# A change to a kernel

A Trainium2 kernel in raw Bass. Each change is traced through the code before it is run; then its result is given, and at the end why.

## The inputs

From the reference program:

~~~python
kernel_name = 'mk_gnn_ffn_d2_gnn_r8_e9f0b8'
~~~

The reference program's inputs, by name, type and shape:

~~~text
x: float32 [6250, 256]
src: int32 [100000]
dst: int32 [100000]
edge_weight: float32 [100000]
L0_gnn_W1: float32 [256, 256]
L0_gnn_al1: float32 [2, 128]
L0_gnn_ar1: float32 [2, 128]
L0_gnn_b1: float32 [2, 128]
L0_gnn_W2: float32 [256, 256]
L0_gnn_al2: float32 [1, 256]
L0_gnn_ar2: float32 [1, 256]
L0_gnn_b2: float32 [1, 256]
L0_ffn_Wg: float32 [256, 8]
L0_ffn_bg: float32 [8]
L0_ffn_W1: float32 [8, 256, 512]
L0_ffn_b1: float32 [8, 512]
L0_ffn_W2: float32 [8, 512, 256]
L0_ffn_b2: float32 [8, 256]
L1_gnn_W1: float32 [256, 256]
L1_gnn_b1: float32 [256]
L1_gnn_W2: float32 [256, 256]
L1_gnn_b2: float32 [256]
L1_gnn_gamma: float32 [256]
L1_gnn_beta: float32 [256]
L1_ffn_Wr: float32 [256, 8]
L1_ffn_br: float32 [8]
L1_ffn_W1: float32 [8, 256, 512]
L1_ffn_b1: float32 [8, 512]
L1_ffn_W2: float32 [8, 512, 256]
L1_ffn_b2: float32 [8, 256]
L1_ffn_gamma: float32 [256]
L1_ffn_beta: float32 [256]
~~~

## The kernel

This version passes the check below. Parts that the changes do not touch are left out, as marked.

~~~python
import concourse.bass as bass
from concourse import mybir
from contextlib import ExitStack
F32 = mybir.dt.float32
BF16 = mybir.dt.bfloat16
I32 = mybir.dt.int32
I16 = mybir.dt.int16
ALU = mybir.AluOpType
ACT = mybir.ActivationFunctionType
AX = mybir.AxisListType
N, D, E = 6250, 256, 100000
HALVES = D // 128
TILE, GROUP_TILES, WIN = 128, 8, 80
GE = TILE * GROUP_TILES
GROUPS = -(-E // GE)
EP = GROUPS * GE
# ... lines 17 to 23 left out
UNROLL = 8
# ... lines 25 to 61 left out
    def sb(self, name, shape, dt=F32):
        return self.ctx.enter_context(self.nc.sbuf_tensor(f"{self.name}_{name}", shape, dt))
# ... lines 64 to 75 left out
def plan_steps(nc, io, keep, dram):
    with Phase(nc, "plan") as ph:
        per = GROUP_TILES
        dst = ph.sb("dst", [GROUPS, per, TILE + 2], I32)
        reset = ph.sb("reset", [GROUPS, per, TILE + 1])
        rr = ph.sb("rr", [GROUPS, 2, 2, per])
        dsti = ph.sb("dsti", [128, TILES], I32)
        first = ph.sb("first", [128, GROUPS], I32)
        last = ph.sb("last", [128, GROUPS], I32)
        firstf = ph.sb("firstf", [128, GROUPS])
        span = ph.sb("span", [128, GROUPS], I32)
# ... lines 87 to 92 left out
        gidxi = ph.sb("gidxi", [128, GROUPS], I32)
        stepi = ph.sb("stepi", [128, 2], I32)
# ... lines 95 to 98 left out
        n0 = ph.sb("n0", [128, 2])
        n0i = ph.sb("n0i", [128, 2], I32)
        gi = ph.sb("gi", [128, 2], I32)
        nit = ph.sb("nit", [1, 1])
        niti = ph.sb("niti", [1, 2], I32)
        lane = ph.sb("lane", [128, 1], I32)
        lanef = ph.sb("lanef", [128, 1])
        winx = ph.sb("winx", [128, WIN], I32)
        nil = ph.sb("nil", [128, 10 * AGG_W])
        checked = NODE_TILES - LEAD
        due = ph.sb("due", [1, checked], I32)
# ... lines 110 to 112 left out
        unit = ph.sb("unit", [1, MAX_UNITS], I32)
        unitf, lead = ph.sb("unitf", [1, MAX_UNITS]), ph.sb("lead", [1, MAX_UNITS])
        tailf, begin = ph.sb("tailf", [1, MAX_UNITS]), ph.sb("begin", [1, 1])
        spare, spares = ph.sb("spare", [1, MAX_UNITS // 2, 2], I32), ph.sb("spares", [1, MAX_UNITS])
        loaded, cols_in, iotas, made, stored, tabs, nils, agg_clear = (
            ph.sem(n) for n in ("loaded", "cols_in", "iotas", "made", "stored", "tabs", "nils", "agg_clear"))
# ... lines 119 to 122 left out
        def _(sp):
# ... lines 124 to 127 left out
            sp.dma_start(keep["src"][:, :], io["src_cols"]).then_inc(cols_in, 16)
            sp.dma_start(keep["ew"][:, :], io["ew_cols"]).then_inc(cols_in, 16)
            sp.wait_ge(made, 1)
            sp.dma_start(dram["n0"].rearrange("o (p c) -> (o p) c", c=2), n0i[0:half, :]).then_inc(stored, 16)
            sp.dma_start(dram["g"].rearrange("o (p c) -> (o p) c", c=2), gi[0:half, :]).then_inc(stored, 16)
            sp.dma_start(dram["n0f"].rearrange("o (p c) -> (o p) c", c=2), n0[0:half, :]).then_inc(stored, 16)
            sp.wait_ge(stored, 48)
            sp.dma_start(keep["n0tab"][:, 0:STEP_TAB], dram["n0"]).then_inc(tabs, 16)
# ... lines 136 to 138 left out
            sp.dma_start(dram["reset1"].rearrange("(p r) w -> p r w", p=GROUPS), reset[:, :, :]).then_inc(stored, 16)
            for h in range(2):
                sp.dma_start(dram["reset2"].rearrange("(p r h) w -> p r h w", p=GROUPS, h=2)[:, :, h, :], reset[:, :, :]) \
                  .then_inc(stored, 16)
            sp.dma_start(dram["rr"], rr[:, :, :, :].rearrange("p c h r -> p (c h r)")).then_inc(stored, 16)
            sp.wait_ge(stored, 112)
# ... lines 145 to 168 left out
        def _(dve):
# ... lines 170 to 220 left out
            dve.scalar_tensor_tensor(n0[:, :], sg[:, :], float(WIN), fg[:, :], ALU.mult, ALU.add)
            dve.drain()
            dve.tensor_scalar(n0[:, :], n0[:, :], float(NP), None, ALU.min)
            dve.drain()
            dve.tensor_copy(n0i[:, :], n0[:, :])
# ... lines 226 to 238 left out
            for c in range(2):
                for h in range(2):
                    dve.tensor_reduce(rr[:, c, h, :], reset[:, :, c:c + TILE], axis=AX.X, op=ALU.min)
# ... lines 242 to 250 left out
            dve.tensor_reduce(tail[:, 0:1], late[:, :], axis=AX.X, op=ALU.max)
# ... lines 252 to 281 left out
class SecondRows:
    def __init__(self, ph, io, keep, dram):
# ... lines 284 to 296 left out
        self.landed = [ph.sem(f"n_landed{k}") for k in range(2)]
# ... lines 298 to 301 left out
    def start_sp(self, sp):
# ... lines 303 to 306 left out
        for k in range(2):
            sp.sem_inc(self.landed[k], 32)
    def load(self, sp, v, k, row, stored, count):
        if stored is not None:
            sp.wait_ge(stored, count)
# ... lines 312 to 314 left out
        sp.dma_start(self.a[k][:, :], self.agg[bass.ds(row, TILE), :]).then_inc(self.agg_in[k], 16)
    def store(self, sp, v, k, row):
        sp.wait_ge(self.z_copied1, v + 2)
        sp.sem_inc(self.tick, 1)
        sp.dma_start(self.table[bass.ds(row, TILE), :], self.z[k][:, :]).then_inc(self.landed[k], 16)
        sp.dma_start(self.erd[bass.ds(row, TILE), :], self.z[k][:, D + 2:D + 3]).then_inc(self.landed[k], 16)
    def finish_sp(self, sp, turns):
        for k in range(2):
            sp.wait_ge(self.landed[k], turns[k] * 32 + 32)
# ... lines 324 to 336 left out
    def copy_out(self, act, v, k, turn):
        act.wait_ge(self.z_done1, v + 2)
        act.wait_ge(self.landed[k], turn * 32 + 32)
        act.activation(self.z[k][:, 0:D], self.psZ[:, 0:D], ACT.Copy)
        act.activation(self.z[k][:, D + 1:D + 3], self.psZ[:, D:D + 2], ACT.Copy).then_inc(self.z_copied1, 1)
# ... lines 342 to 362 left out
    def augment(self, dve):
# ... lines 364 to 368 left out
        for hf in range(HALVES):
            for a in range(2):
                dve.tensor_reduce(self.Waug[:, hf, D + a:D + a + 1], self.prod[:, hf, a, :], axis=AX.X, op=ALU.add)
# ... lines 372 to 382 left out
        dve.drain().then_inc(self.h_ready2, 1)
def edge_walk(nc, keep, dram, name, table, heads, nodes=None):
    H = heads
    HW = D // H + 1
    HS = HW + 2
    RW, AW = H * HS, H * HW
    ROWS, PT, CT1 = H * PAIR_TILES, PAIR_TILES, PAIR_TILES + 1
    ident = keep["ident"]
    er_line = dram["er2" if H == 2 else "er1"].rearrange("(o n) h -> o (n h)", o=1)
    agg = dram["agg"]
    with Phase(nc, name) as ph:
        Z = [ph.sb(f"rows{k}", [128, PT, RW]) for k in range(UNROLL // 2)]
        idx = [ph.sb(f"idx{k}", [128, GROUP_TILES], I32) for k in range(UNROLL)]
        LOCAL_AHEAD = 6
        dloc = [ph.sb(f"dloc{k}", [128, GROUP_TILES]) for k in range(UNROLL)]
        HOTS = 4 if H == 1 else UNROLL
        S = [ph.sb(f"whot{k}", [128, GROUP_TILES, WIN]) for k in range(HOTS)] if H == 1 else None
        CE = [ph.sb(f"carry{k}", [WIN, H]) for k in range(HOTS)]
        wsb = [ph.sb(f"window{k}", [WIN, AW]) for k in range(2)]
        P = [ph.ps(f"part{k}", [128, 512]) for k in range(2)]
        S0 = [ph.sb(f"hot{k}", [128, GROUP_TILES, WIN]) for k in range(HOTS)]
        work = ph.ps("work", [128, 512])
        winx = work[:, 0:WIN]
        INS = UNROLL // 2
        erB = [ph.sb(f"erB{k}", [128, 2, WIN, H]) for k in range(INS)]
        picked = ph.sb("picked", [128, GROUP_TILES, WIN])
        R = [ph.sb(f"reset{k}", [ROWS, TILE + 1]) for k in range(INS)]
# ... lines 410 to 420 left out
        rows_bank = ph.ps("row_scores", [128, 512])
        psT = rows_bank[0:ROWS, 0:TILE]
        psR = rows_bank[0:1, TILE:TILE + 2 * ROWS]
        psK = rows_bank[0:ROWS, TILE + 2 * ROWS:TILE + 2 * ROWS + 2]
        X0 = ROWS
        psC = ph.ps("cols", [128, 512])
        Cf = work[0:ROWS, WIN:WIN + TILE]
        Wp = work[:, WIN + TILE:WIN + TILE + H * CT1].rearrange("p (h t) -> p h t", h=H)
        er = ph.sb("er", [128, H, PT])
# ... lines 430 to 438 stand in the diff
            ph.sem(n) for n in ("idx_ready", "local_ready", "hot0_ready", "hot_ready", "scaled_ready", "done8", "win_ready2", "stored", "consts",
                                "pool_tick", "act_tick", "pe_tick", "dve_tick"))
        node = nodes(ph) if nodes else None
        block = ph.block()
        PAIRS = UNROLL // 2
        AHEAD = 3
        def row_of(eng, v):
            return eng.value_load(keep["seqtab"][0:1, bass.ds(v, 1)], min_val=0, max_val=NODE_ROWS - TILE)
        def pairs_left(eng):
# ... lines 448 to 452 left out
        def group(eng, s):
            return eng.value_load(keep["gtab"][0:1, bass.ds(s, 1)], min_val=0, max_val=GROUPS - 1)
        def first_node(eng, s):
            return eng.value_load(keep["n0tab"][0:1, bass.ds(s, 1)], min_val=0, max_val=NP)
        @block.sync
        def _(sp):
            def load(p, q):
                sp.wait_ge(inputs_used4, p + 1)
                sp.sem_inc(sp_tick, 1)
                for j in range(2):
                    g, n0 = group(sp, p * 2 + j), first_node(sp, p * 2 + j)
                    one = bass.ds(g, 1)
                    sp.dma_start(erB[q][:, j, :, :].rearrange("p n h -> p (n h)"),
                                 er_line[:, bass.ds(n0 * H, WIN * H)].to_broadcast([128, WIN * H])).then_inc(inputs[q], 16)
                    sp.dma_start(R[q][j * GROUP_TILES * H:(j + 1) * GROUP_TILES * H, :],
                                 dram[f"reset{H}"][bass.ds(g * (GROUP_TILES * H), GROUP_TILES * H), :]) \
# ... lines 469 to 478 left out
            with sp.Fori(0, n) as i:
                for m in range(1, PAIRS + 1):
                    p = i * PAIRS + m
                    if node:
                        node.load(sp, p, m % 2, row_of(sp, p), stored, i * (32 * PAIRS) + (32 * m - 16))
# ... lines 484 to 486 left out
            if node:
# ... lines 488 to 490 left out
                node.load(sp, u, 1, row_of(sp, u), stored, n * (16 * UNROLL) + 48)
                with sp.Fori(0, left) as i:
                    node.load(sp, i * 2 + (u + 1), 0, row_of(sp, i * 2 + (u + 1)), None, None)
                    node.store(sp, i * 2 + u, 1, row_of(sp, i * 2 + u))
                    node.load(sp, i * 2 + (u + 2), 1, row_of(sp, i * 2 + (u + 2)), None, None)
                    node.store(sp, i * 2 + (u + 1), 0, row_of(sp, i * 2 + (u + 1)))
                node.store(sp, left * 2 + u, 1, row_of(sp, left * 2 + u))
                node.finish_sp(sp, [left + (n * (PAIRS // 2) + 1)] * 2)
            for p in range(AHEAD):
                sp.wait_ge(inputs[(1 + p) % INS], n * LOADS + LOADS)
# ... lines 501 to 525 stand in the diff
                last = act.activation(dloc[k][:, :], keep["dst"][:, cols], ACT.Identity,
                                      bias=keep["minus_n0B"][:, bass.ds(s, 1)])
                last.then_inc(local_ready, 1)
            def exps(p, q):
                act.wait_ge(x_ready, p + 1)
                if H == 2:
                    act.activation(Wp[:, 0, :], Dd[:, 0, :], ACT.Exp, scale=-1.0)
                act.activation(W[q][:, :, :], Dd[:, :, :], ACT.Exp, scale=-1.0).then_inc(w_ready, 1)
                act.wait_ge(w_ready, p + 1)
                act.sem_inc(act_tick, 1)
            def scale(s, k, w):
                if H == 1:
                    act.wait_ge(hot0_ready, s + 1)
                    act.wait_ge(done8, s + (UNROLL + 1 - HOTS))
                for t in range(GROUP_TILES):
                    col = k % 2 * GROUP_TILES + t
                    if H == 1:
                        last = act.activation(S[k % HOTS][:, t, :], S0[k % HOTS][:, t, :], ACT.Copy, scale=w[:, 0, col:col + 1])
                    else:
                        row = Z[k // 2][:, col, HS:HS + HW]
# ... lines 546 to 554 stand in the diff
                act.wait_ge(win_ready2, s + 3)
                act.dma_start(agg[bass.ds(n0, WIN), 0:AW], wsb[k % 2][:, :]).then_inc(stored, 16)
                local(s + LOCAL_AHEAD, (k + LOCAL_AHEAD) % UNROLL)
            act.sem_inc(win_ready2, 2)
            act.sem_inc(scaled_ready, HOTS)
# ... lines 560 to 567 stand in the diff
            exps(0, 0)
            scale(0, 0, W[0])
            scale(1, 1, W[0])
            act.dma_start(agg[NODE_ROWS:NODE_ROWS + WIN, 0:AW], wsb[1][:, :]).then_inc(stored, 16)
            with act.Fori(0, n) as i:
                for m in range(PAIRS):
                    p = i * PAIRS + m
                    w = W[(m + 1) % 2]
                    exps(i * PAIRS + (m + 1), (m + 1) % 2)
                    scale(i * UNROLL + (2 * m + 2), (2 * m + 2) % UNROLL, w)
# ... lines 578 to 591 left out
                left = pairs_left(act)
                u = n * PAIRS + 1
                node.head(act, u, 1)
                node.copy_out(act, u, 1, n * (PAIRS // 2))
                with act.Fori(0, left) as i:
                    for k in range(2):
                        node.head(act, i * 2 + (u + 1 + k), k)
                        node.copy_out(act, i * 2 + (u + 1 + k), k, i + (n * (PAIRS // 2) + 1))
            act.wait_ge(stored, n * (16 * UNROLL) + 48)
            act.sem_inc(act_tick, 1)
# ... lines 602 to 607 stand in the diff
            def turn_el(p, b, turn):
                for j in range(2):
# ... lines 610 to 616 stand in the diff
                pe.transpose(psR[:, 0:ROWS], Fl[:, TILE - 1:TILE], ident[0:ROWS, 0:ROWS])
                pe.transpose(psR[:, ROWS:2 * ROWS], Bl[:, 0:1], ident[0:ROWS, 0:ROWS]).then_inc(ends_turned, 1)
            def turn_ins(p):
                pe.wait_ge(ins_ready, p + 1)
                pe.sem_inc(row_tick, 1)
                pe.matmul(psK[:, 0:1], ends[:, 0:PT, :].rearrange("o t h -> o (t h)"), ones[:, 0:1], start=True, stop=True)
                pe.matmul(psK[:, 1:2], begins[:, 1:CT1, :].rearrange("o t h -> o (t h)"), ones[:, 0:1],
                          start=True, stop=True).then_inc(ins_turned, 1)
            def columns(p):
                pe.wait_ge(max_ready, p + 1)
                pe.matmul(psC[:, X0:X0 + 2 * H], ones[:, :], row_ends[:, 0:2, :].rearrange("o c h -> o (c h)"), start=True, stop=True)
                pe.transpose(psC[:, 0:X0], M[:, :], ident[0:ROWS, 0:ROWS]).then_inc(cols, 1)
            def products(s, k, quarter):
                if quarter == 0:
                    pe.wait_ge(hot_ready, s + 1)
                    pe.wait_ge(win_ready2, s + 1)
                    pe.wait_ge(scaled_ready, s + (HOTS + 1))
# ... lines 634 to 636 left out
                for t in range(quarter * part, (quarter + 1) * part):
                    if t == GROUP_TILES - 1:
                        pe.wait_ge(win_ready2, s + 2)
                        for h in range(H):
                            cols = slice(h * HW, (h + 1) * HW)
                            pe.matmul(P[k % 2][0:1, cols], CE[k % HOTS][:, h:h + 1], wsb[1 - k % 2][:, cols],
# ... lines 643 to 646 left out
                    if t == GROUP_TILES - 1:
                        last.then_inc(done8, 1)
# ... lines 649 to 692 left out
        def _(dve):
            dve.memset(ones[:, :], 1.0)
            dve.sem_inc(inputs_used4, INS)
# ... lines 696 to 702 left out
            dve.drain().then_inc(consts, 1)
            if node:
                node.augment(dve)
            def hot(s, k):
                dve.wait_ge(local_ready, s + 1)
                if H == 1:
                    dve.wait_ge(scaled_ready, s + 1)
                else:
                    dve.wait_ge(done8, s + 1)
                wide = [128, GROUP_TILES, WIN]
                dve.tensor_tensor(S0[k % HOTS][:, :, :], winx.unsqueeze(1).to_broadcast(wide),
                                  dloc[k][:, :].unsqueeze(2).to_broadcast(wide), ALU.is_equal).then_inc(hot0_ready, 1)
            def targets(q, j, k):
                wide = [128, GROUP_TILES, WIN]
                for h in range(H):
                    dve.tensor_tensor(picked[:, :, :], S0[k % HOTS][:, :, :], erB[q][:, j, :, h].unsqueeze(1).to_broadcast(wide), ALU.mult)
                    dve.drain()
# ... lines 720 to 726 stand in the diff
                dve.tensor_copy(ends[:, 0, :], ends[:, PT, :])
                dve.drain().then_inc(ends_ready, 1)
            def carries(p, q):
                dve.wait_ge(ends_turned, p + 1)
                turned = psR[:, :].rearrange("o (c t h) -> o c h t", c=2, h=H)
                reset = rr[q][:, :, :, :, :].rearrange("o c h j t -> o c h (j t)")
                for h in range(H):
                    dve.tensor_tensor_scan(ends[:, 1:CT1, h], reset[:, 0, h, :], turned[:, 0, h, :],
                                           ends[:, 0, h:h + 1], ALU.add, ALU.max)
                    dve.tensor_tensor_scan(begins[:, PT - 1::-1, h], reset[:, 1, h, ::-1], turned[:, 1, h, ::-1],
                                           -BIG, ALU.add, ALU.max)
                dve.drain().then_inc(ins_ready, 1)
                dve.tensor_tensor(foremost, ends[:, 0, :], begins[:, 0, :], ALU.max)
            def scan_maxima(p, q):
                dve.wait_ge(ins_turned, p + 1)
# ... lines 742 to 747 left out
                dve.drain().then_inc(max_ready, 1)
            def logits(p, b):
                dve.wait_ge(cols, p + 1)
# ... lines 751 to 753 left out
                dve.tensor_tensor(X[:, :, :, PT], psC[:, X0:X0 + 2 * H].rearrange("p (c h) -> p c h", h=H),
                                  erB[b][:, 0, 0, :].unsqueeze(1).to_broadcast([128, 2, H]), ALU.add).then_inc(inputs_used4, 1)
# ... lines 756 to 760 left out
                dve.drain().then_inc(x_ready, 1)
            def hots(s, k, w):
                dve.wait_ge(done8, s + (UNROLL + 1 - HOTS))
                if k % 2 == 0:
                    last = dve.tensor_scalar(CE[k % HOTS][:, :], w[0:WIN, :, PT], keep["carry"][0:WIN, bass.ds(s, 1)], None,
                                             ALU.mult)
                else:
                    for h in range(H):
                        last = dve.tensor_copy(CE[k % HOTS][:, h:h + 1], keep["carry"][0:WIN, bass.ds(s, 1)])
# ... lines 770 to 773 left out
                last.then_inc(hot_ready, 1)
# ... lines 775 to 784 left out
            def weights(p, m, s):
                logits(p, m % PAIRS)
                dve.wait_ge(w_ready, p + 1)
# ... lines 788 to 858 left out
def chunk_rows(ap, c):
    return ap[bass.ds(c * CH, CH), :].rearrange("(t p) w -> p t w", p=NT)
def attention_rows(nc, io, keep, dram):
    H = 2
    HW = D // H + 1
# ... lines 864 to 867 left out
    with Phase(nc, "rows1") as ph:
# ... lines 869 to 928 left out
        def _(act):
# ... lines 930 to 936 left out
            def head(c, k, used):
                act.wait_ge(tr_ready, c + 1)
                act.wait_ge(z_tiles8, c * CT + CT)
                for hf in range(HALVES):
                    last = act.activation(hT[k][:, hf, :], psT[hf][:, 0:CH], ACT.Copy)
# ... lines 942 to 944 left out
            def tail(c, k, used):
                act.wait_ge(stored2, c + 1)
                for t in range(CT):
                    act.wait_ge(z_tiles8, c * CT + (2 * CT + t + 1))
                    row = z[k][:, t, :].rearrange("p (h w) -> p h w", w=HS)
                    act.activation(row[:, :, 0:HW - 1], psZ[t][:, 0:D].rearrange("p (h w) -> p h w", w=HW - 1), ACT.Copy)
                    act.activation(row[:, :, HW:HS], psZ[t][:, D:AW].rearrange("p (c h) -> p h c", h=H), ACT.Copy) \
# ... lines 952 to 973 left out
        def _(dve):
# ... lines 975 to 979 left out
            for hf in range(HALVES):
                for a in range(2):
                    dve.tensor_reduce(Waug[:, hf, D + a * H:D + (a + 1) * H],
                                      prod[:, hf, a, :].rearrange("p (h d) -> p h d", h=H), axis=AX.X, op=ALU.add)
# ... lines 984 to 997 left out
def after_attention(nc, io, keep, dram):
    ident = keep["ident"]
    with Phase(nc, "post") as ph:
# ... lines 1001 to 1004 left out
        before = ph.sb("before", [NT, EXPERTS, EXPERTS])
# ... lines 1006 to 1056 left out
        def _(act):
            act.wait_ge(w_in, 64)
            def std(c, k, used):
# ... lines 1060 to 1067 left out
                for hf in range(HALVES):
                    last = act.activation(hT[:, hf, :], psT[hf][:, 0:CH], ACT.Copy)
# ... lines 1070 to 1086 left out
        def _(dve):
            dve.wait_ge(w_in, 64)
            dve.tensor_reduce(limit[:, :], before[:, :, :], axis=AX.X, op=ALU.add)
# ... lines 1090 to 1112 left out
            def rank_experts(c, k, used):
# ... lines 1114 to 1124 left out
                dve.tensor_reduce(rank[:, :, :], cmp[:, :, :, :], axis=AX.X, op=ALU.add)
                dve.tensor_reduce(lost[:, :, :], cmp[:, :, :, :].rearrange("p t e o -> p t o e"), axis=AX.X, op=ALU.add)
# ... lines 1127 to 1129 left out
                dve.tensor_tensor(keep["mask"][:, bass.ds(c * CT, CT), :], rank[:, :, :],
# ... lines 1131 to 1133 left out
def dispatch(nc, io, keep, dram):
    TT = CHUNKS * CT
    with Phase(nc, "disp") as ph:
# ... lines 1137 to 1143 left out
        cnt, cnti = ph.sb("cnt", [NT, EXPERTS]), ph.sb("cnti", [NT, EXPERTS], I32)
        blk, blki = ph.sb("blk", [NT, EXPERTS]), ph.sb("blki", [NT, EXPERTS], I32)
# ... lines 1146 to 1148 left out
        slot, sloti = ph.sb("slot", [NT, TT, 2]), ph.sb("sloti", [NT, TT, 2], I32)
        col, coli, row = ph.sb("col", [NT, TT, 2]), ph.sb("coli", [NT, TT, 2], I32), ph.sb("row", [NT, TT, 2])
        tok, toki = ph.sb("tok", [NT, TT, 2]), ph.sb("toki", [NT, TT, 2], I32)
        line, linei = ph.sb("line", [NT, 128]), ph.sb("linei", [NT, 128], I32)
        trash, trashi = ph.sb("trash", [128, SLOT_COLS + 4]), ph.sb("trashi", [128, SLOT_COLS + 4], I32)
# ... lines 1154 to 1157 left out
        lane, lanef = ph.sb("lane", [NT, 1], I32), ph.sb("lanef", [NT, 1])
        ecmp, ecnt, ecnti = ph.sb("ecmp", [NT, EXPERTS]), ph.sb("ecnt", [NT, 1]), ph.sb("ecnti", [NT, 1], I32)
        nbi, nbh = ph.sb("nbi", [1, 1], I32), ph.sb("nbh", [1, 1], I32)
        psW, psS, psL = ph.ps("within", [NT, 512]), ph.ps("tot", [NT, 512]), ph.ps("list", [128, 512])
        names = "tri_in counted slots made listed2 tab iot consts tick".split()
        tri_in, counted, slots, made, listed2, tab, iot, consts, tick = (ph.sem(n) for n in names)
# ... lines 1164 to 1173 left out
        def _(pool):
# ... lines 1175 to 1178 left out
            pool.drain().then_inc(consts, 1)
# ... lines 1180 to 1193 left out
        def _(dve):
# ... lines 1195 to 1199 left out
            dve.wait_ge(consts, 1)
# ... lines 1201 to 1210 left out
            dve.tensor_reduce(cnt[:, :], tot[:, :, :], axis=AX.X, op=ALU.add)
# ... lines 1212 to 1245 left out
            dve.tensor_reduce(slot[:, :, 0], pos[:, :, :], axis=AX.X, op=ALU.max)
            dve.tensor_reduce(slot[:, :, 1], hi[:, :, :], axis=AX.X, op=ALU.min)
# ... lines 1248 to 1286 left out
def experts(nc, io, keep, dram):
    ident = keep["ident"]
    BT = BLOCK // 128
    with Phase(nc, "exp") as ph:
# ... lines 1291 to 1301 left out
        idx = [ph.sb(f"idx{k}", [128, BT], I32) for k in range(2)]
        home = [ph.sb(f"home{k}", [128, BT], I32) for k in range(2)]
# ... lines 1304 to 1326 left out
        def _(sp):
            def load_weights(b, k):
                e = sp.value_load(keep["blktab"][0:1, bass.ds(b, 1)], min_val=0, max_val=EXPERTS - 1)
                one = bass.ds(e, 1)
# ... lines 1331 to 1342 left out
        def _(pool):
            def gather(b, k, turn):
                pool.wait_ge(h_used2, b + 1)
                pool.sem_inc(pair, 1)
                for t in range(BT):
                    pool.indirect_dma_start(
                        out=h[k][:, t, :], out_offset=None, in_=dram["h"],
                        in_offset=bass.IndirectOffsetOnAxis(ap=idx[k][:, t:t + 1], axis=0)).then_inc(rows_in[k], 16)
            def scatter(b, k):
                pool.wait_ge(y_ready, b + 1)
                pool.sem_inc(pair, 1)
                for t in range(BT):
                    pool.indirect_dma_start(
                        out=dram["ys"], out_offset=bass.IndirectOffsetOnAxis(ap=home[k][:, t:t + 1], axis=0),
                        in_=y[k][:, t, :], in_offset=None).then_inc(store[k], 16)
            pool.wait_ge(h_used2, 2)
            for k in range(2):
                for t in range(BT):
                    pool.indirect_dma_start(
                        out=dram["ys"], out_offset=bass.IndirectOffsetOnAxis(ap=home[k][:, t:t + 1], axis=0),
                        in_=y[k][:, t, :], in_offset=None).then_inc(store[k], 16)
            m = all_but_one(pool)
            gather(0, 0, 0)
            gather(1, 1, 0)
            with pool.Fori(0, m) as i:
                for k in range(2):
                    gather(i * 2 + (k + 2), k, i + 1)
# ... lines 1370 to 1416 left out
        def _(dve):
            dve.sem_inc(psy_used2, 2)
            for k in range(2):
                dve.tensor_copy(idx[k][:, :], keep["rows_of"][:, k * BT:(k + 1) * BT])
# ... lines 1421 to 1423 left out
            def copy(b, k, turn):
# ... lines 1425 to 1427 left out
                dve.tensor_copy(idx[k][:, :], keep["rows_of"][:, bass.ds((b + 2) * BT, BT)]).then_inc(h_used2, 1)
            def rows(b, k, turn, next_copy):
# ... lines 1430 to 1432 left out
                dve.tensor_copy(home[k][:, :], keep["home"][:, bass.ds(b * BT, BT)])
# ... lines 1434 to 1508 left out
            def scale(c, k, used):
                dve.wait_ge(std_ready, c + 1)
                dve.wait_ge(h2_store[k], used * 16 + 16)
                normalise(dve, h2[k][:, :, 0:D], x2[k], mv[k], rstd)
                dve.drain().then_inc(h2_ready, 1)
            pipeline(dve, (add, 1), (scale, 0))
def mean_walk(nc, io, keep, dram):
    HW, PT = D + 1, PAIR_TILES
    PAIRS, HOTS, LOCAL_AHEAD = UNROLL // 2, 4, 4
    ident, acc, agg, table = keep["ident"], keep["acc"], dram["agg"], dram["h2"]
    with Phase(nc, "walk3") as ph:
        Z = [ph.sb(f"rows{k}", [128, PT, HW]) for k in range(PAIRS)]
        idx = [ph.sb(f"idx{k}", [128, GROUP_TILES], I32) for k in range(UNROLL)]
        dloc = [ph.sb(f"dloc{k}", [128, GROUP_TILES]) for k in range(UNROLL)]
        weight = [ph.sb(f"weight{k}", [128, GROUP_TILES]) for k in range(UNROLL)]
        S0 = [ph.sb(f"hot{k}", [128, GROUP_TILES, WIN]) for k in range(HOTS)]
        S = [ph.sb(f"whot{k}", [128, GROUP_TILES, WIN]) for k in range(HOTS)]
        CE = [ph.sb(f"carry{k}", [WIN, 1]) for k in range(HOTS)]
        wsb = [ph.sb(f"window{k}", [WIN, HW]) for k in range(2)]
        P = [ph.ps(f"part{k}", [128, 512]) for k in range(2)]
# ... lines 1529 to 1537 stand in the diff
        b1 = ph.sb("n_b1", [128, HALVES])
        b2, beta = ph.sb("n_b2", [1, D]), ph.sb("n_beta", [1, D])
        gamma = ph.sb("n_gamma", [128, D])
        ones = ph.sb("n_ones", [1, 128])
        a = [ph.sb(f"n_agg{k}", [TILE, HW]) for k in range(2)]
        h2, x2, x3, h3 = ([ph.sb(f"n_{n}{k}", [TILE, D]) for k in range(2)] for n in ("h2_", "x2_", "x3_", "h3_"))
        inv = ph.sb("n_inv", [TILE, 1])
        mean = ph.sb("n_mean", [TILE, D])
        meanT = ph.sb("n_meanT", [128, HALVES, TILE])
        g = [ph.sb(f"n_g{k}", [128, HALVES, TILE]) for k in range(2)]
# ... lines 1548 to 1561 left out
        def row_of(eng, v):
            return eng.value_load(keep["seqtab"][0:1, bass.ds(v, 1)], min_val=0, max_val=NODE_ROWS - TILE)
# ... lines 1564 to 1569 left out
        def group(eng, s):
            return eng.value_load(keep["gtab"][0:1, bass.ds(s, 1)], min_val=0, max_val=GROUPS - 1)
        def first_node(eng, s):
            return eng.value_load(keep["n0tab"][0:1, bass.ds(s, 1)], min_val=0, max_val=NP)
# ... lines 1574 to 1592 left out
        def _(sp):
# ... lines 1594 to 1603 left out
            def nodes(base, half, c, on):
                k = c % 2
                if on[0]:
                    row = bass.ds(row_of(sp, base + c), TILE)
# ... lines 1608 to 1614 left out
                if on[2]:
                    row = bass.ds(row_of(sp, base + (c - 2)), TILE)
# ... lines 1617 to 1619 left out
                if on[3]:
                    row = bass.ds(row_of(sp, base + (c - 3)), TILE)
# ... lines 1622 to 1624 left out
            def pair(base, half, c, turn, on, ahead):
                if c:
                    sp.wait_ge(stored, base * 32 + (32 * c - 16))
                    sp.sem_inc(sp_tick, 1)
                nodes(base, half, c, on)
            n, rest = all_pairs(sp, pair)
            sp.wait_ge(stored, n * (16 * UNROLL) + 48)
            sp.sem_inc(sp_tick, 1)
            all_nodes_left(sp, rest, nodes)
            left = pairs_left(sp)
            for k in range(2):
                sp.wait_ge(x_landed[k], left * 16 + n * (8 * PAIRS) + 32)
                sp.wait_ge(h_landed[k], left * 16 + n * (8 * PAIRS) + 32)
# ... lines 1638 to 1662 stand in the diff
                               bias=keep["minus_n0B"][:, bass.ds(s, 1)])
                act.activation(weight[k][:, :], keep["ew"][:, cols], ACT.Copy).then_inc(local_ready, 1)
            def scale(s, k):
                act.wait_ge(hot0_ready, s + 1)
                act.wait_ge(done8, s + (UNROLL + 1 - HOTS))
                for t in range(GROUP_TILES):
                    last = act.activation(S[k % HOTS][:, t, :], S0[k % HOTS][:, t, :], ACT.Copy,
# ... lines 1670 to 1678 stand in the diff
                act.dma_start(agg[bass.ds(n0, WIN), 0:HW], wsb[k % 2][:, :]).then_inc(stored, 16)
                local(s + LOCAL_AHEAD, (k + LOCAL_AHEAD) % UNROLL)
            def mean_features(v):
                act.wait_ge(mean_turned1, v + 2)
                act.wait_ge(hid_done1, v + 1)
                act.activation(meanT[:, :, :], psA[:, 0:HALVES * TILE].rearrange("p (h n) -> p h n", h=HALVES),
                               ACT.Copy).then_inc(meanT_ready1, 1)
            def gelu(v, k):
                act.wait_ge(hid_done1, v + 2)
                act.wait_ge(msg_done2, v + 1)
# ... lines 1689 to 1703 left out
            def features(v):
                row = row_of(act, v)
                act.wait_ge(turned2, v + 3)
                act.activation(acc[:, :, bass.ds(row, TILE)],
                               psT[:, 0:HALVES * TILE].rearrange("p (h n) -> p h n", h=HALVES),
                               ACT.Copy).then_inc(acc_done1, 1)
# ... lines 1710 to 1736 left out
                if on[2]:
                    root2(base + (c - 2), k)
                    normed(base + (c - 2), k, half + (c - 2) // 2)
                if on[3]:
                    features(base + (c - 3))
            act.sem_inc(win_ready2, 2)
            act.sem_inc(h3_ready2, 2)
            act.sem_inc(meanT_ready1, 1)
            act.sem_inc(g_ready1, 1)
# ... lines 1746 to 1753 stand in the diff
            scale(1, 1)
            act.dma_start(agg[NODE_ROWS:NODE_ROWS + WIN, 0:HW], wsb[1][:, :]).then_inc(stored, 16)
            _, rest = all_pairs(act, pair)
            all_nodes_left(act, rest, nodes)
# ... lines 1758 to 1763 stand in the diff
            pe.wait_ge(consts, 1)
            pe.wait_ge(w_in, 96)
            def products(s, k, quarter):
                if quarter == 0:
                    pe.wait_ge(hot_ready, s + 1)
                    pe.wait_ge(win_ready2, s + 1)
                    pe.wait_ge(scaled_ready, s + 1)
                    pe.sem_inc(pe_tick, 1)
                part = GROUP_TILES // 4
                for t in range(quarter * part, (quarter + 1) * part):
                    if t == GROUP_TILES - 1:
                        pe.wait_ge(win_ready2, s + 2)
# ... lines 1776 to 1781 stand in the diff
                pe.wait_ge(mean_ready2, v + 3)
                pe.wait_ge(meanT_ready1, v + 1)
                pe.sem_inc(pe_tick, 1)
                for hf in range(HALVES):
                    last = pe.transpose(psA[:, hf * TILE:(hf + 1) * TILE], mean[:, hf * 128:(hf + 1) * 128], ident[:, :])
                last.then_inc(mean_turned1, 1)
            def hidden(v):
                pe.wait_ge(meanT_ready1, v + 2)
                pe.wait_ge(g_ready1, v + 1)
# ... lines 1791 to 1811 left out
            def pair(base, half, c, turn, on, ahead):
                m = c % PAIRS
                s = turn * UNROLL + 2 * m
                pe.wait_ge(gathered[2 * m], turn * (16 * GROUP_TILES) + 16 * GROUP_TILES)
# ... lines 1816 to 1823 left out
                pe.wait_ge(gathered[2 * m + 1], turn * (16 * GROUP_TILES) + 16 * GROUP_TILES)
# ... lines 1825 to 1842 left out
        def _(dve):
# ... lines 1844 to 1847 left out
            dve.drain().then_inc(consts, 1)
# ... lines 1849 to 1852 left out
            def hot(s, k):
                dve.wait_ge(local_ready, s + 1)
                dve.wait_ge(done8, s + (UNROLL + 1 - HOTS))
                wide = [128, GROUP_TILES, WIN]
                dve.tensor_tensor(S0[k % HOTS][:, :, :], winx.unsqueeze(1).to_broadcast(wide),
                                  dloc[k][:, :].unsqueeze(2).to_broadcast(wide), ALU.is_equal).then_inc(hot0_ready, 1)
                dve.tensor_copy(CE[k % HOTS][:, :], keep["carry"][0:WIN, bass.ds(s, 1)]).then_inc(hot_ready, 1)
# ... lines 1860 to 1921 left out
def pick_experts(nc, io, keep, dram):
    acc, ident = keep["acc"], keep["ident"]
    with Phase(nc, "route") as ph:
        Wr = ph.sb("wr", [128, HALVES, EXPERTS])
        br = ph.sb("br", [1, EXPERTS])
        before = ph.sb("before", [1, EXPERTS, EXPERTS])
# ... lines 1928 to 1961 left out
        def _(dve):
            dve.memset(ones[:, :], 1.0)
            dve.tensor_reduce(mean[:, :], acc[:, :, 0:N], axis=AX.X, op=ALU.add)
            dve.drain()
            dve.tensor_scalar(mean[:, :], mean[:, :], 1.0 / N, None, ALU.mult).then_inc(mean_ready, 1)
            def softmax(x, w, turn, out):
                dve.tensor_reduce(m[:, :], x, axis=AX.X, op=ALU.max)
# ... lines 1969 to 1973 left out
                dve.tensor_reduce(s[:, :], y, axis=AX.X, op=ALU.add)
# ... lines 1975 to 2002 left out
            dve.tensor_reduce(load[:, :], cmp[:, :, :], axis=AX.X, op=ALU.add)
            dve.drain()
            for q in range(2):
# ... lines 2006 to 2010 left out
                dve.tensor_reduce(tw[:, q:q + 1], ex[:, :], axis=AX.X, op=ALU.add)
                dve.tensor_reduce(ti[:, q:q + 1], sc[:, :], axis=AX.X, op=ALU.add)
# ... lines 2013 to 2019 left out
def batch_ffn(nc, io, keep, dram, out):
# ... lines 2021 to 2025 left out
    with Phase(nc, "ffn") as ph:
# ... lines 2027 to 2049 left out
        PAIRS = WHOLE // 2
        def rows_of(ap, c, tiles):
            return ap[bass.ds(c * FCH, tiles * TILE), :].rearrange("(t p) w -> p t w", p=TILE)
# ... lines 2053 to 2058 left out
        def _(sp):
            sp.sem_inc(stored2, 2)
            for q in range(K):
                e = sp.value_load(keep["expert"][0:1, q:q + 1], min_val=0, max_val=EXPERTS - 1)
                one = bass.ds(e, 1)
# ... lines 2064 to 2117 left out
        def _(pe):
            pe.sem_inc(g_used2, 2)
            pe.wait_ge(scaled, 1)
            def up(c, u, tiles):
                q, hc = divmod(u, HC)
                for hf in range(HALVES):
                    last = pe.matmul(psH[u % 2][:, 0:tiles * TILE], W1[:, q, hf, hc * 128:(hc + 1) * 128],
                                     acc[:, hf, bass.ds(c * FCH, tiles * TILE)], start=hf == 0, stop=hf == HALVES - 1)
# ... lines 2126 to 2181 left out
def program(nc, io, out):
    def scratch(name, shape, dt=F32):
        return nc.dram_tensor(name, shape, dt).ap()
    dram = {
        "n0": scratch("step_n0", [1, STEP_TAB], I32), "g": scratch("step_group", [1, STEP_TAB], I32),
# ... lines 2187 to 2192 left out
        "blk": scratch("block_expert", [1, MAX_BLOCKS], I32),
        "x3": scratch("x3", [NODE_ROWS, D]), "h3": scratch("h3", [NODE_ROWS, D]),
    }
    with Phase(nc, "keep") as kp:
        keep = {
            "ident": kp.sb("ident", [128, 128]), "src": kp.sb("src", [128, TILES], I32),
            "ew": kp.sb("ew", [128, TILES]), "dst": kp.sb("dst", [128, TILES]),
            "winx": kp.sb("winx", [128, WIN]), "n0tab": kp.sb("n0tab", [1, STEP_TAB + 2], I32),
            "gtab": kp.sb("gtab", [1, STEP_TAB], I32), "minus_n0B": kp.sb("minus_n0B", [128, STEP_TAB]),
            "nodeB": kp.sb("nodeB", [128, STEP_TAB]), "carry": kp.sb("carry", [128, STEP_TAB]),
            "seqtab": kp.sb("seqtab", [1, MAX_UNITS], I32), "tail": kp.sb("tail", [1, 2], I32), "expert": kp.sb("expert", [1, 2], I32),
            "expert_w": kp.sb("expert_w", [128, 2]), "mask": kp.sb("mask", [NT, CHUNKS * CT, EXPERTS]),
            "rows_of": kp.sb("rows_of", [128, SLOT_COLS + 4], I32), "home": kp.sb("home", [128, SLOT_COLS + 4], I32),
            "blktab": kp.sb("blktab", [1, MAX_BLOCKS + 2], I32),
# ... lines 2207 to 2224 left out
def host_layout(v):
# ... lines 2226 to 2228 left out
    def cols(b):
        return arr(b.reshape(HALVES, 128).T)
    src, dst, ew = v["src"], v["dst"], v["edge_weight"]
    src = np.concatenate([src, np.zeros(EP - E, src.dtype)])
# ... lines 2233 to 2235 left out
    before = np.tril(np.ones((EXPERTS, EXPERTS), np.float32), -1)
    return {
        "x": arr(np.concatenate([v["x"], np.zeros((NP - N, D), v["x"].dtype)])),
        "src_cols": arr(src.reshape(TILES, TILE).T), "ew_cols": arr(ew.reshape(TILES, TILE).T),
# ... lines 2240 to 2244 left out
        "b_gat1": cols(v["L0_gnn_b1"]), "b_gat2": arr(v["L0_gnn_b2"].reshape(1, D)),
# ... lines 2246 to 2251 left out
        "gnn_b1": cols(v["L1_gnn_b1"]), "gnn_b2": arr(v["L1_gnn_b2"][None]),
# ... lines 2253 to 2271 left out
~~~

## The check

Each version is built for the chip and then run in the instruction-level simulator with its race detector on. The run must end, and the outputs must be finite and agree with the reference within bounds. A version can fail by a data race, a semaphore race, a deadlock, NaN or inf, wrong values, a read of memory that it has not written, or a refusal by the build. The simulator fills memory that was never written with NaN and refuses most reads of bytes that still belong to an earlier tile.

## Change 1, to the kernel above

~~~diff
--- before.py
+++ after.py
@@ -430,9 +430,9 @@
         X, L = ph.sb("x", [128, 2, H, CT1]), ph.sb("l", [128, 2, H, CT1])
         LOADS = 16 * (2 + 2 + 2)
         inputs = [ph.sem(f"inputs{k}") for k in range(INS)]
-        (cols, inputs_used4, el_turned, ends_ready, ends_turned, ins_ready, ins_turned, max_ready, x_ready, w_ready,
+        (cols, inputs_used4, el_turned4, ends_ready, ends_turned, ins_ready, ins_turned, max_ready, x_ready, w_ready,
          sp_tick, row_tick) = (ph.sem(n) for n in (
-             "cols", "inputs_used4", "el_turned", "ends_ready", "ends_turned", "ins_ready", "ins_turned", "max_ready",
+             "cols", "inputs_used4", "el_turned4", "ends_ready", "ends_turned", "ins_ready", "ins_turned", "max_ready",
              "x_ready", "w_ready", "sp_tick", "row_tick"))
         gathered = [ph.sem(f"gathered{k}") for k in range(UNROLL)]
         (idx_ready, local_ready, hot0_ready, hot_ready, scaled_ready, done8, win_ready2, stored, consts, pool_tick, act_tick, pe_tick, dve_tick) = (
@@ -501,25 +501,26 @@
             sp.sem_inc(sp_tick, 1)
         @block.gpsimd
         def _(pool):
-            def gather(s, k):
+            def gather(s, k, landed, count):
+                g = group(pool, s)
+                pool.wait_ge(landed, count)
+                pool.tensor_copy(idx[k][:, :], keep["src"][:, bass.ds(g * GROUP_TILES, GROUP_TILES)]) \
+                    .then_inc(idx_ready, 1)
+                pool.wait_ge(idx_ready, s + 1)
                 pool.wait_ge(done8, s + 1)
-                pool.wait_ge(idx_ready, s + 1)
                 pool.sem_inc(pool_tick, 1)
                 for t in range(GROUP_TILES):
                     pool.indirect_dma_start(
                         out=Z[k // 2][:, k % 2 * GROUP_TILES + t, :], out_offset=None, in_=table,
                         in_offset=bass.IndirectOffsetOnAxis(ap=idx[k][:, t:t + 1], axis=0)).then_inc(gathered[k], 16)
             n = turns(pool)
-            gather(0, 0)
-            gather(1, 1)
+            gather(0, 0, el_turned4, 1)
+            gather(1, 1, el_turned4, 1)
             with pool.Fori(0, n) as i:
                 for j in range(UNROLL):
-                    gather(i * UNROLL + (j + 2), (j + 2) % UNROLL)
+                    gather(i * UNROLL + (j + 2), (j + 2) % UNROLL, el_turned4, i * PAIRS + ((j + 2) // 2 + 1))
         @block.scalar
         def _(act):
-            def copy_idx(g, k):
-                act.activation(idx[k][:, :], keep["src"][:, bass.ds(g * GROUP_TILES, GROUP_TILES)],
-                               ACT.Copy).then_inc(idx_ready, 1)
             def local(s, k):
                 g = group(act, s)
                 cols = bass.ds(g * GROUP_TILES, GROUP_TILES)
@@ -546,9 +547,8 @@
                         last = act.activation(row, row, ACT.Copy, scale=w[:, 1, col:col + 1])
                 last.then_inc(scaled_ready, 1)
             def window(s, k, started):
-                n0, after = first_node(act, s), group(act, s + UNROLL)
+                n0 = first_node(act, s)
                 act.wait_ge(done8, s + (UNROLL + 1))
-                copy_idx(after, k)
                 if started is not None:
                     act.wait_ge(stored, started)
                 act.activation(wsb[k % 2][:, :], P[k % 2][0:WIN, 0:AW], ACT.Copy).then_inc(win_ready2, 1)
@@ -560,8 +560,6 @@
             act.wait_ge(consts, 1)
             if node:
                 node.start_act(act)
-            for s in range(UNROLL):
-                copy_idx(group(act, s), s)
             for s in range(LOCAL_AHEAD):
                 local(s, s)
             n = turns(act)
@@ -602,6 +600,7 @@
         @block.tensor
         def _(pe):
             pe.sem_inc(done8, UNROLL)
+            pe.sem_inc(el_turned4, PAIRS)
             pe.wait_ge(consts, 1)
             if node:
                 node.start_pe(pe)
@@ -610,7 +609,7 @@
                     pe.wait_ge(gathered[2 * b + j], turn * (16 * GROUP_TILES))
                 el = Z[b][:, :, :].rearrange("p t (h w) -> p (t h) w", w=HS)[:, :, HW]
                 pe.transpose(psT[:, :], el, ident[:, :]) \
-                  .then_inc(el_turned, 1)
+                  .then_inc(el_turned4, 1)
             def turn_ends(p):
                 pe.wait_ge(ends_ready, p + 1)
                 pe.sem_inc(row_tick, 1)
@@ -720,7 +719,7 @@
                     dve.tensor_reduce(er[:, h, j * GROUP_TILES:(j + 1) * GROUP_TILES], picked[:, :, :], axis=AX.X, op=ALU.add)
                     dve.drain()
             def scan_el(p, q):
-                dve.wait_ge(el_turned, p + 1)
+                dve.wait_ge(el_turned4, p + (PAIRS + 1))
                 dve.tensor_tensor_scan(Fl[:, :], R[q][:, 0:TILE], psT[:, :], -BIG, ALU.add, ALU.max)
                 dve.tensor_tensor_scan(Bl[:, TILE - 1::-1], R[q][:, TILE:0:-1], psT[:, TILE - 1::-1], -BIG,
                                        ALU.add, ALU.max)
@@ -1529,9 +1528,9 @@
         work = ph.ps("work", [128, 512])
         winx = work[:, 0:WIN]
         gathered = [ph.sem(f"gathered{k}") for k in range(UNROLL)]
-        (idx_ready, local_ready, hot0_ready, hot_ready, scaled_ready, done8, win_ready2, stored, consts, pool_tick,
+        (idx_ready, local_ready, hot0_ready, hot_ready, scaled_ready, done8, rows_seen8, win_ready2, stored, consts, pool_tick,
          act_tick, pe_tick, dve_tick, sp_tick) = (ph.sem(n) for n in (
-             "idx_ready", "local_ready", "hot0_ready", "hot_ready", "scaled_ready", "done8", "win_ready2", "stored",
+             "idx_ready", "local_ready", "hot0_ready", "hot_ready", "scaled_ready", "done8", "rows_seen8", "win_ready2", "stored",
              "consts", "pool_tick", "act_tick", "pe_tick", "dve_tick", "sp_tick"))
         W1 = ph.sb("n_w1", [128, HALVES, D])
         W2 = ph.sb("n_w2", [128, HALVES, D])
@@ -1638,25 +1637,26 @@
             sp.sem_inc(sp_tick, 1)
         @block.gpsimd
         def _(pool):
-            def gather(s, k):
+            def gather(s, k, landed, count):
+                g = group(pool, s)
+                pool.wait_ge(landed, count)
+                pool.tensor_copy(idx[k][:, :], keep["src"][:, bass.ds(g * GROUP_TILES, GROUP_TILES)]) \
+                    .then_inc(idx_ready, 1)
+                pool.wait_ge(idx_ready, s + 1)
                 pool.wait_ge(done8, s + 1)
-                pool.wait_ge(idx_ready, s + 1)
                 pool.sem_inc(pool_tick, 1)
                 for t in range(GROUP_TILES):
                     pool.indirect_dma_start(
                         out=Z[k // 2][:, k % 2 * GROUP_TILES + t, :], out_offset=None, in_=table,
                         in_offset=bass.IndirectOffsetOnAxis(ap=idx[k][:, t:t + 1], axis=0)).then_inc(gathered[k], 16)
             n, _ = turns(pool)
-            gather(0, 0)
-            gather(1, 1)
+            gather(0, 0, rows_seen8, 1)
+            gather(1, 1, rows_seen8, 2)
             with pool.Fori(0, n) as i:
                 for j in range(UNROLL):
-                    gather(i * UNROLL + (j + 2), (j + 2) % UNROLL)
+                    gather(i * UNROLL + (j + 2), (j + 2) % UNROLL, rows_seen8, i * UNROLL + (j + 3))
         @block.scalar
         def _(act):
-            def copy_idx(g, k):
-                act.activation(idx[k][:, :], keep["src"][:, bass.ds(g * GROUP_TILES, GROUP_TILES)],
-                               ACT.Copy).then_inc(idx_ready, 1)
             def local(s, k):
                 cols = bass.ds(group(act, s) * GROUP_TILES, GROUP_TILES)
                 act.activation(dloc[k][:, :], keep["dst"][:, cols], ACT.Identity,
@@ -1670,9 +1670,8 @@
                                           scale=weight[k][:, t:t + 1])
                 last.then_inc(scaled_ready, 1)
             def window(s, k, started):
-                n0, after = first_node(act, s), group(act, s + UNROLL)
+                n0 = first_node(act, s)
                 act.wait_ge(done8, s + (UNROLL + 1))
-                copy_idx(after, k)
                 act.wait_ge(stored, started)
                 act.activation(wsb[k % 2][:, :], P[k % 2][0:WIN, 0:HW], ACT.Copy).then_inc(win_ready2, 1)
                 act.wait_ge(win_ready2, s + 3)
@@ -1746,8 +1745,6 @@
             act.sem_inc(acc_done1, 1)
             act.wait_ge(consts, 1)
             act.wait_ge(w_in, 96)
-            for s in range(UNROLL):
-                copy_idx(group(act, s), s)
             for s in range(LOCAL_AHEAD):
                 local(s, s)
             scale(0, 0)
@@ -1758,6 +1755,7 @@
         @block.tensor
         def _(pe):
             pe.sem_inc(done8, UNROLL)
+            pe.sem_inc(rows_seen8, UNROLL)
             pe.sem_inc(mean_turned1, 1)
             pe.sem_inc(hid_done1, 1)
             pe.sem_inc(turned2, 2)
@@ -1776,6 +1774,8 @@
                         pe.matmul(P[k % 2][0:1, 0:HW], CE[k % HOTS][:, :], wsb[1 - k % 2][:, :], start=False, stop=False)
                     last = pe.matmul(P[k % 2][0:WIN, 0:HW], S[k % HOTS][:, t, :], Z[k // 2][:, k % 2 * GROUP_TILES + t, :],
                                      start=t == 0, stop=t == GROUP_TILES - 1)
+                    if t == 0:
+                        last.then_inc(rows_seen8, 1)
                     if t == GROUP_TILES - 1:
                         last.then_inc(done8, 1)
             def turn_mean(v):
~~~

### Trace

1. Hunks in order.
- Edge walk names: semaphore `el_turned` becomes `el_turned4`.
- Edge-walk pool: `gather` gains `landed, count`, loads `group(pool, s)`, and writes `idx[k]` itself.
- Edge-walk scalar: `copy_idx` is removed, from `window` and from the prologue of 8.
- Edge-walk tensor: `pe.sem_inc(el_turned4, PAIRS)` is added, and the transpose increments the new name.
- Edge-walk vector: `scan_el` waits for `p + (PAIRS + 1)`.
- Mean walk: new semaphore `rows_seen8`, primed with 8 and incremented by the `t == 0` matmul. The pool and scalar edits match the first walk.

2. Can `idx[k]` be rewritten in the edge walk while the DMAs of group s-8 still read it? `UNROLL` is 8, so `PAIRS` is 4. Group s-8 belongs to pair s//2 - 4. After priming with 4, the transpose of that pair raises the count to 4 + (s//2 - 4) + 1 = s//2 + 1.
- Prologue, s=0 and s=1: count 1, met by the priming alone; nothing has used those slots.
- i=0, j=0..5 (s=2..7): counts 2,2,3,3,4,4, all within the primed 4, on first-use slots.
- i=0, j=6 (s=8, k=0): (8)//2+1 = 5, the transpose of pair 0. j=7 (s=9, k=1): 9//2+1 = 5, again pair 0, which holds groups 0 and 1.
- i=3, j=2 (s=28, k=4): 12+2+1 = 15, which is 28//2+1.
- Last trip, i=n-1, j=7: s=8n+1 and count 4(n-1)+5 = 4n+1, pair 4n-4.

3. Does that transpose prove that the DMAs finished? `turn_el` runs `pe.wait_ge(gathered[2 * b + j], turn * (16 * GROUP_TILES))` for both j, and a group posts 8 DMAs of 16, or 128. The full multiple means that all eight landed, since no later gather on that slot can be in flight before this copy. The Trainium skill's DMA page says only the full increment proves landing, and the full count is what is awaited. The chain DMA, `gathered`, transpose, `el_turned4`, pool copy is closed. The calls of `turn_el` are in left-out lines; `scan_el` expects one per pair.

4. Is the priming confusable with a transpose? Both come from the tensor engine. `pe.sem_inc(el_turned4, PAIRS)` is issued before any transpose, which also waits for gathered rows. Pool cannot issue its first gather until the primed value is visible, so no transpose can fire before it. `scan_el` for p=0 needs 5, that is 4 plus transpose 0. For p=7 it needs 12, transpose 7. The vector engine therefore cannot be released by priming.

5. Is the new index visible to the DMA? `tensor_copy` carries `.then_inc(idx_ready, 1)`, followed by `pool.wait_ge(idx_ready, s + 1)`. Copies run s=0,1,2,..., so at s=0 the value becomes 1, at s=9 it becomes 10, and at s=8n+1 it becomes 8n+2. Only Pool increments it now, as both scalar sources are deleted. The GPSIMD page of the Trainium skill warns that consecutive Pool instructions do not synchronise the eight cores; this completion wait supplies the order before descriptor generation.

6. Is the new copy legal? Both `keep["src"]` and `idx[k]` are I32 in SBUF, [128, 8], so Pool touches no PSUM. Node numbers are below 2^24, so even an fp32 path keeps them exact. The slice offset is at most (98-1)*8 = 776 with `GROUPS` = 98, ending at 784 columns. `keep["src"]` and `gtab` are filled in the plan phase, and the scalar engine already read both in these walks. The phase's closing barrier is in left-out lines.

7. What went with the removed scalar code? Formerly group s+8 had its index copied after `act.wait_ge(done8, s + (UNROLL + 1))`, product s finished. Pool still has `pool.wait_ge(done8, s + 1)` before writing Z: for s=8 this is 9, product 0 done. With H==2 the scalar engine scales Z in place, but `products` waits `scaled_ready, s + (HOTS + 1)` before reading, so `done8` covers it. The remaining `window` still waits `done8` before reading P, and `stored` before overwriting `wsb`.

8. The prologue copies used to follow `act.wait_ge(consts, 1)`, so the first gathers may now start before `consts`. Does anything before `consts` write Z or `idx`? The printed vector line sets `ones`; lines 696 to 702 and 1844 to 1847 are left out. Each gather fills the whole row width of its Z tile from the table, so the printed code needs no prior fill there. In the mean walk `w_in` also drops out of the chain; it concerns weights that Pool never reads.

9. Mean walk counts: `rows_seen8` starts at 8, and group r's first matmul raises it to r+9. Group s must follow r=s-8, hence s+1.
- s=0 and s=1 use 1 and 2.
- i=0: j=0 gives 3 for s=2, j=5 gives 8 for s=7, j=6 gives 9 for s=8.
- i=2, j=3 (s=21): 16+6 = 22.
- Last: 8(n-1)+10 = 8n+2 for s=8n+1.
The `t == 0` matmul occurs once, in quarter 0 (`part` = 2), and is a different instruction from the t=7 one carrying `done8`. The pair waits `gathered[2 * m]` for 128*(turn+1), and `gathered[2 * m + 1]` likewise. The placement between those waits is left out, but the matmul reads Z, so each must precede its own group's product. Matmuls complete in program order by the tensor-engine page of the Trainium skill, so the counts cannot be met out of order.

10. Can a cycle form? Pool's new wait needs the transpose of pair s//2-4, or the first matmul of s-8. Both precede the last matmul of group s-8, which the existing `done8` wait already demands. The new wait is therefore never stronger than an old one. `idx_ready` now depends only on Pool's own preceding copy, and the scalar engine has fewer duties. One semaphore is added in the mean walk, beside roughly forty, against the 256 on the core, of which some are reserved.

11. Weighing: no race, miscount or cycle follows from the printed lines. The riskiest new access is Pool's write of `idx[k]` against eight indirect DMAs of group s-8. It is closed by `pool.wait_ge(landed, count)`, whose counts s//2+1 and s+1 match the `gathered` waits behind them. What remains is the hidden code before `consts` and the unseen calls of `turn_el`. The forecast is a pass.

Verdict before the run: it passes the check (chance of passing: 90 in 100).

### Result

The version passed the check. It also gave the right result on a Trainium2 chip.

## Why change 1 passed

A near version failed with a data race:

~~~text
RaceCondition: Single-core race (core 0)
WRITE(walk1_idx0) without proper synchronization with prior op READ(walk1_idx0) that updates walk1_s_gathered0 to 16, but this WRITE only waited on walk1_s_gathered0 >= 0 since its last clear or decrement (224 increments before that are not counted).
Prior Instruction I-1912 :  PL DMACopy out=[dt.float32@walk1_rows0_set:[[4192, 128], [1, 262]]] in=[dt.float32@z_two_heads_set:[[262, 6272], [1, 262]], dt.int32@walk1_idx0_set:[[8, 128], [1, 1]], R[Pool_last_index_1910]] queue=qPoolDynamic mode=Copy oob_is_err=True cce_op=AluOpType.bypass single_packet=False ant_dge_precooked=False  update:S[walk1_s_gathered0]+=16
[cut]
~~~

From that version to this one (the hunks that bear on the fault; 3 others are left out):

~~~diff
--- before.py
+++ after.py
@@ -393,5 +393,5 @@
     with Phase(nc, name) as ph:
         Z = [ph.sb(f"rows{k}", [128, PT, RW]) for k in range(UNROLL // 2)]
-        idx = [ph.sb(f"idx{k}", [128, GROUP_TILES], I32) for k in range(2)]
+        idx = [ph.sb(f"idx{k}", [128, GROUP_TILES], I32) for k in range(UNROLL)]
         LOCAL_AHEAD = 6
         dloc = [ph.sb(f"dloc{k}", [128, GROUP_TILES]) for k in range(UNROLL)]
@@ -502,6 +502,8 @@
         @block.gpsimd
         def _(pool):
-            def gather(s, k):
-                pool.tensor_copy(idx[k % 2][:, :], keep["src"][:, bass.ds(group(pool, s) * GROUP_TILES, GROUP_TILES)]) \
+            def gather(s, k, landed, count):
+                g = group(pool, s)
+                pool.wait_ge(landed, count)
+                pool.tensor_copy(idx[k][:, :], keep["src"][:, bass.ds(g * GROUP_TILES, GROUP_TILES)]) \
                     .then_inc(idx_ready, 1)
                 pool.wait_ge(idx_ready, s + 1)
@@ -511,11 +513,11 @@
                     pool.indirect_dma_start(
                         out=Z[k // 2][:, k % 2 * GROUP_TILES + t, :], out_offset=None, in_=table,
-                        in_offset=bass.IndirectOffsetOnAxis(ap=idx[k % 2][:, t:t + 1], axis=0)).then_inc(gathered[k], 16)
+                        in_offset=bass.IndirectOffsetOnAxis(ap=idx[k][:, t:t + 1], axis=0)).then_inc(gathered[k], 16)
             n = turns(pool)
-            gather(0, 0)
-            gather(1, 1)
+            gather(0, 0, el_turned4, 1)
+            gather(1, 1, el_turned4, 1)
             with pool.Fori(0, n) as i:
                 for j in range(UNROLL):
-                    gather(i * UNROLL + (j + 2), (j + 2) % UNROLL)
+                    gather(i * UNROLL + (j + 2), (j + 2) % UNROLL, el_turned4, i * PAIRS + ((j + 2) // 2 + 1))
         @block.scalar
         def _(act):
@@ -599,4 +601,5 @@
         def _(pe):
             pe.sem_inc(done8, UNROLL)
+            pe.sem_inc(el_turned4, PAIRS)
             pe.wait_ge(consts, 1)
             if node:
@@ -607,5 +610,5 @@
                 el = Z[b][:, :, :].rearrange("p t (h w) -> p (t h) w", w=HS)[:, :, HW]
                 pe.transpose(psT[:, :], el, ident[:, :]) \
-                  .then_inc(el_turned, 1)
+                  .then_inc(el_turned4, 1)
             def turn_ends(p):
                 pe.wait_ge(ends_ready, p + 1)
@@ -1515,5 +1518,5 @@
     with Phase(nc, "walk3") as ph:
         Z = [ph.sb(f"rows{k}", [128, PT, HW]) for k in range(PAIRS)]
-        idx = [ph.sb(f"idx{k}", [128, GROUP_TILES], I32) for k in range(2)]
+        idx = [ph.sb(f"idx{k}", [128, GROUP_TILES], I32) for k in range(UNROLL)]
         dloc = [ph.sb(f"dloc{k}", [128, GROUP_TILES]) for k in range(UNROLL)]
         weight = [ph.sb(f"weight{k}", [128, GROUP_TILES]) for k in range(UNROLL)]
@@ -1635,6 +1638,8 @@
         @block.gpsimd
         def _(pool):
-            def gather(s, k):
-                pool.tensor_copy(idx[k % 2][:, :], keep["src"][:, bass.ds(group(pool, s) * GROUP_TILES, GROUP_TILES)]) \
+            def gather(s, k, landed, count):
+                g = group(pool, s)
+                pool.wait_ge(landed, count)
+                pool.tensor_copy(idx[k][:, :], keep["src"][:, bass.ds(g * GROUP_TILES, GROUP_TILES)]) \
                     .then_inc(idx_ready, 1)
                 pool.wait_ge(idx_ready, s + 1)
@@ -1644,11 +1649,11 @@
                     pool.indirect_dma_start(
                         out=Z[k // 2][:, k % 2 * GROUP_TILES + t, :], out_offset=None, in_=table,
-                        in_offset=bass.IndirectOffsetOnAxis(ap=idx[k % 2][:, t:t + 1], axis=0)).then_inc(gathered[k], 16)
+                        in_offset=bass.IndirectOffsetOnAxis(ap=idx[k][:, t:t + 1], axis=0)).then_inc(gathered[k], 16)
             n, _ = turns(pool)
-            gather(0, 0)
-            gather(1, 1)
+            gather(0, 0, rows_seen8, 1)
+            gather(1, 1, rows_seen8, 2)
             with pool.Fori(0, n) as i:
                 for j in range(UNROLL):
-                    gather(i * UNROLL + (j + 2), (j + 2) % UNROLL)
+                    gather(i * UNROLL + (j + 2), (j + 2) % UNROLL, rows_seen8, i * UNROLL + (j + 3))
         @block.scalar
         def _(act):
@@ -1751,4 +1756,5 @@
         def _(pe):
             pe.sem_inc(done8, UNROLL)
+            pe.sem_inc(rows_seen8, UNROLL)
             pe.sem_inc(mean_turned1, 1)
             pe.sem_inc(hid_done1, 1)
@@ -1769,4 +1775,6 @@
                     last = pe.matmul(P[k % 2][0:WIN, 0:HW], S[k % HOTS][:, t, :], Z[k // 2][:, k % 2 * GROUP_TILES + t, :],
                                      start=t == 0, stop=t == GROUP_TILES - 1)
+                    if t == 0:
+                        last.then_inc(rows_seen8, 1)
                     if t == GROUP_TILES - 1:
                         last.then_inc(done8, 1)
~~~

The place most open to failure is Pool's `tensor_copy` into `idx[k]`, because eight indirect DMAs of an earlier group may still be reading that buffer.

The near version shows this. It had `idx` in `range(2)`, wrote `idx[k % 2]`, and put no wait on landed rows before the copy. In walk1, group 2 reuses the buffer of group 0. The waits that follow the copy come too late to protect the buffer: `idx_ready` covers the copy itself, and `done8` at least s + 1 is, for group 2, satisfied by the priming of 8. The message names the write of `walk1_idx0` against the read by I-1912, which raises `walk1_s_gathered0` to 16, with only >= 0 awaited. The writer is not named; it is likely group 2's copy.

Now `pool.wait_ge(landed, count)` precedes the copy, and each buffer is reused only after eight groups. For s = 8 the count is 5, that is 4 primed plus the transpose of pair 0. `turn_el` waits for both groups' `gathered` before that transpose. In walk3, s = 8 waits for 9, that is 8 primed plus the `t == 0` matmul of group 0, behind a wait of 128.

The rule comes from the message and the DMA page: program order on Pool does not finish a DMA; its full semaphore count, awaited directly or through a chain, does. The near version's walk3 fault was not run.

The trace in hindsight. The forecast was right. Steps 2, 3 and 9 decided it: they asked whether the copy could overtake the old group's DMAs, and found the counts s//2 + 1 and s + 1 behind the full `gathered` waits. Recounted, s = 28 needs 15, s = 21 needs 22, and the last trip needs 4n + 1 and 8n + 2. Step 3 rested on left-out calls of `turn_el` and their `turn` values, step 8 on left-out lines before `consts`, step 9 on the left-out placement of the products between the `gathered` waits, and step 10's "roughly forty" semaphores was an estimate. The simulator's pass settles the first three for this check, and the chip gave the right result as well.

To carry over. When the writer of an index buffer moves onto the queue that issues the indirect DMAs, check that the rewrite waits, directly or through a consumer, for the full count of the DMAs that read that buffer, and subtract any priming before counting.
